# A change to a kernel

A Trainium2 kernel in raw Bass. Each change is traced through the code before it is run; then its result is given, and at the end why.

## The inputs

From the reference program:

~~~python
kernel_name = 'mk_gnn_preln_d2_gnn_r32_8db48f'
~~~

The reference program's inputs, by name, type and shape:

~~~text
x: float32 [625, 512]
src: int32 [10000]
dst: int32 [10000]
edge_type_3: int32 [10000]
node_type_3: int32 [625]
L0_gnn_W_rel: float32 [3, 512, 512]
L0_gnn_b_rel: float32 [3, 512]
L0_gnn_W_self: float32 [3, 512, 512]
L0_gnn_b_self: float32 [3, 512]
L1_gnn_W_qkv: float32 [1536, 512]
L1_gnn_b_qkv: float32 [1536]
L1_gnn_W_ff: float32 [512, 512]
L1_gnn_b_ff: float32 [512]
~~~

## The kernel

This version passes the check below. Parts that the changes do not touch are left out, as marked.

~~~python
from contextlib import ExitStack
import concourse.bass as bass
from concourse import mybir
F32 = mybir.dt.float32
F32R = mybir.dt.float32r
F16 = mybir.dt.float16
F8 = mybir.dt.float8e4
I32 = mybir.dt.int32
ALU = mybir.AluOpType
ACT = mybir.ActivationFunctionType
AX = mybir.AxisListType
P = 128
BIG = 1.0e30
EPS = 1e-5
EXACT16 = 2048
def gnn_kernel(nc, x_d, src_d, dst_d, etype_d, ntype_d, wrel_d, brel_d, wself_d, bself_d,
               wqkv_d, bqkv_d, wff_d, bff_d, out_d):
    N, D = x_d.shape
    E = src_d.shape[0]
    R = wrel_d.shape[0]
    T = wself_d.shape[0]
    DK = 64
    H = D // DK
    KD = D // P
    NT = -(-N // P)
    NP = NT * P
    LAST = N - (NT - 1) * P
    EVEN = LAST // 16 * 16
    EL = 125
    EC = E // EL
    WIN = 32
    NW = NP // WIN
    G = 6
    HALF = NP // 2
    NWT = R + T
    SCALE = float(DK) ** -0.5
    BG = 32
    BROWS = 2 * BG + R + T
    NS, NPR = 3, 6
    assert (N, D, E, R, T) == (625, 512, 10000, 3, 3) and EC * EL == E
    with ExitStack() as ctx:
        def sb(name, shape, dt):
            return ctx.enter_context(nc.sbuf_tensor(name, shape, dt))
        def sem(name):
            return ctx.enter_context(nc.semaphore(name))
        xs = sb("xs", [P, NT, D], F32)
        ident = sb("ident", [P, P], F32)
# ... lines 48 to 52 left out
        edges_i = sb("edges_i", [EC, 3, EL], I32)
        edge_keys = sb("edge_keys", [P, 2, 96], F32)
        ntype_i = sb("ntype_i", [NT, P], I32)
        ntype_f = sb("ntype_f", [NT, P], F32)
        type_mask = sb("type_mask", [P, NT, T], F32)
# ... lines 58 to 60 left out
        bqkv_r = sb("bqkv_r", [3 * KD, P], F32)
        bqk = sb("bqk", [P, 2 * KD], F32)
# ... lines 63 to 66 left out
        win_c = sb("win_c", [NW, 4], F32)
        bounds = sb("bounds", [1, 3, 32], I32)
        bounds_f = sb("bounds_f", [1, 4, 32], F32)
# ... lines 70 to 80 left out
        Z_BYTES = 2 * KD * NP * 4
        W_BYTES = 2 * KD * D * 4
        RAW_BYTES = KD * D * 4
        ctx.enter_context(nc.sbuf_tensor("arena", [P, 167936 // 4], F32))
        arena0 = nc.sbuf_base - 167936
        def place(name, offset, shape, dt):
            return nc.alloc_sbuf_tensor_at(name, shape, dt, offset=arena0 + offset)
        o_z1, o_z0 = 0, Z_BYTES
        o_w = 2 * Z_BYTES
        o_raw = o_w + 2 * W_BYTES
        o_r4 = o_raw + 2 * RAW_BYTES + 2048
# ... lines 92 to 97 left out
        h16 = place("h16", o_r4, [P, 2, NT, D], F16)
        adjT = place("adjT", o_r4 + 10240, [P, NT, R, NP], F16)
        adjT_res = place("adjT_res", o_r4 + 29440, [P, NT, R, NP], F8)
        src_hot = place("src_hot", o_r4 + 39040, [P, 2, G, NP], F16)
        dst_hot = place("dst_hot", o_r4 + 54400, [P, 2, G, R * WIN], F16)
        iota = place("iota", o_r4 + 56704, [P, R, NP], F16)
        mcount = place("mcount", o_r4 + 39040, [P, 2, 512], F32)
        edges_f = place("edges_f", o_r4 + 60544, [EC, 2, EL], F32)
        mlog = place("mlog", o_r4 + 43136, [P, 2, 512], F32)
        self_sum = place("self_sum", o_ss, [P, NT, D], F32)
        in0 = place("in0", o_z0, [P, NT, D], F32)
# ... lines 109 to 121 left out
        banks = ctx.enter_context(nc.psum_tensor("banks", [P, 8, 512], F32))
        s_fill = sem("s_fill")
        s_edges = sem("s_edges")
        s_nodes = sem("s_nodes")
# ... lines 126 to 131 left out
        s_keys = sem("s_keys")
        s_prep = sem("s_prep")
        s_chain = sem("s_chain")
        s_src = [sem("s_src0"), sem("s_src1")]
        s_dst = [sem("s_dst0"), sem("s_dst1")]
        s_slot = [sem("s_slot0"), sem("s_slot1")]
        s_win = sem("s_win")
        s_adj = sem("s_adj")
        s_res = sem("s_res")
# ... lines 141 to 188 left out
        def z_units(r):
            return [("z", r, dt, half) for dt in range(KD) for half in range(2)]
# ... lines 191 to 210 left out
        def bank(u):
            return banks[:, 5 + number[u] % 3, :]
        def used_weights(eng, q):
            if q < T:
                eng.wait_ge(s_unit, number[("self", q, NT - 1)] + 1)
            else:
                eng.wait_ge(s_gemm, q - T + 1)
# ... lines 218 to 220 left out
        def m_cols(part):
            return (0, 4 * P) if part == 0 else (4 * P, P)
        TURN, PV, RB, FF, FF_STEP = 3.2, 2.8, 10.8, 2.2, 0.3
# ... lines 224 to 238 left out
        KCOPY = [(a, hh) for a in range(KD) for hh in range(2)]
        KCOPY_DVE = [(a, 1) for a in range(KD - 2, KD)]
        KCOPY_POOL = [c for c in KCOPY if c not in KCOPY_DVE]
        def split_count(n):
            return 4 * min(n, KD) + 2 * max(n - KD, 0)
        WINDOW_CHUNKS, BOUNDS, EDGE_KEYS, MASKS, BIASES = 6, 9, 10, 16, 18
        BIASES_IN = 9 * 16
        b_raw = ybuf[0:BROWS, 0, :]
        block = ctx.enter_context(nc.Block())
        @block.sync
        def _(sp):
            for k, arr in ((1, dst_d), (2, etype_d), (0, src_d)):
                sp.dma_start(edges_i[:, k, :], arr.rearrange("(c p) -> c p", p=EL)).then_inc(s_edges, 16)
            sp.wait_ge(s_fill, 2)
            sp.dma_start(xs[:, 0:NT - 1, :], x_d[0:(NT - 1) * P, :].rearrange("(t p) d -> p t d", p=P)
                         ).then_inc(s_x, 16)
            sp.dma_start(xs[0:EVEN, NT - 1, :], x_d[(NT - 1) * P:(NT - 1) * P + EVEN, :]).then_inc(s_x, 16)
            sp.dma_start(xs[EVEN:LAST, NT - 1, :], x_d[(NT - 1) * P + EVEN:N, :]).then_inc(s_x, 16)
            sp.wait_ge(s_x, 48)
            for q in range(NWT + 4):
                if q >= 2 and q - 2 < NWT:
                    sp.wait_ge(s_wlo, KD * (q - 1))
                elif q >= 2:
                    sp.wait_ge(s_unit, number[("wt", q - 2 - NWT, KD - 1)] + 1)
                if q < T:
                    w = wself_d[q].rearrange("(k p) n -> p k n", p=P)
                elif q < NWT:
                    w = wrel_d[q - T].rearrange("(k p) n -> p k n", p=P)
                elif q < NWT + 3:
                    w = wqkv_d[(q - NWT) * D:(q - NWT + 1) * D, :].rearrange("(k p) n -> p k n", p=P)
                else:
                    w = wff_d.rearrange("(k p) n -> p k n", p=P)
                sp.dma_start(raw[q % 2][:], w).then_inc(s_raw[q % 2], 16)
            for it in range(NT):
                rows = P if it < NT - 1 else EVEN
                sp.wait_ge(s_fin, it + 1)
                sp.dma_start(out_d[it * P:it * P + rows, :], ybuf[0:rows, it % 2, :]).then_inc(s_out[it % 2], 16)
            it = NT - 1
            sp.dma_start(out_d[it * P + EVEN:N, :], ybuf[EVEN:LAST, it % 2, :]).then_inc(s_out[it % 2], 16)
            sp.wait_ge(s_out[0], 16 * (-(-NT // 2) + 1))
            sp.wait_ge(s_out[1], 16 * (NT // 2))
        @block.gpsimd
        def _(pool):
            nc.gpsimd.memset(ntype_i[:], 0).then_inc(s_fill, 1)
            nc.gpsimd.memset(xs[:, NT - 1, :], 0.0).then_inc(s_fill, 1)
            nc.gpsimd.memset(ident[:], 0.0).then_inc(s_fill, 1)
            pool.wait_ge(s_fill, 3)
            nc.gpsimd.affine_select(out=ident[:], in_=ident[:], compare_op=ALU.not_equal, fill=1.0, base=0,
                                    pattern=[[-1, P]], channel_multiplier=1).then_inc(s_fill, 1)
            nc.gpsimd.iota(win_iota[:], [[WIN, 2]], base=0, channel_multiplier=WIN,
                           allow_small_or_imprecise_dtypes=True).then_inc(s_fill, 1)
            nc.gpsimd.iota(c_iota[:, 0, :], [[1, EC]], base=1, channel_multiplier=0,
                           allow_small_or_imprecise_dtypes=True).then_inc(s_fill, 1)
            nc.gpsimd.iota(c_iota[:, 1, :], [[-1, EC]], base=EC, channel_multiplier=0,
                           allow_small_or_imprecise_dtypes=True).then_inc(s_fill, 1)
            nc.gpsimd.memset(edge_keys[:], -1.0).then_inc(s_fill, 1)
            nc.gpsimd.iota(iota[:], [[1, R * NP]], base=0, channel_multiplier=0,
                           allow_small_or_imprecise_dtypes=True).then_inc(s_fill, 1)
            pool.wait_ge(s_fill, 4)
            nc.gpsimd.tensor_copy(ident16[:], ident[:]).then_inc(s_fill, 1)
            nc.gpsimd.memset(sel6[:], 0.0).then_inc(s_fill, 1)
            nc.gpsimd.memset(mask6[:], 0.0).then_inc(s_fill, 1)
            nc.gpsimd.memset(eps_c[:], EPS).then_inc(s_fill, 1)
            pool.wait_ge(s_fill, 11)
            for r in range(R):
                nc.gpsimd.memset(sel6[:, r, r:BROWS:BG], 1.0).then_inc(s_fill, 1)
            def weights_lo(q, kt):
                pool.wait_ge(s_whi, q + 1)
                nc.gpsimd.tensor_tensor(w_hl[q % 2][:, 1, kt], raw[q % 2][:, kt],
                                        w_hl[q % 2][:, 0, kt].bitcast(F32), ALU.subtract).then_inc(s_wlo, 1)
            pieces = {0: [(0, 0), (0, 1)], 1: [(0, 2), (0, 3)]}
            for q, w0 in ((1, 2), (2, 6), (3, 11)):
                for kt in range(KD):
                    pieces[w0 + kt] = [(q, kt)]
            for w in range(NW):
                for q, kt in pieces.get(w, []):
                    weights_lo(q, kt)
                if 8 <= w < 8 + NT:
                    it = w - 8
                    pool.wait_ge(s_h16hi, it + 1)
                    nc.gpsimd.tensor_tensor(h16[:, 1, it, :], in0[:, it, :], h16[:, 0, it, :], ALU.subtract
                                            ).then_inc(s_h16lo, 1)
# ... lines 321 to 331 left out
            for it in range(NT):
                pool.wait_ge(s_bias, BIASES_IN)
                pool.wait_ge(s_y, it + 1)
                nc.gpsimd.tensor_tensor(xs[:, it, :], xs[:, it, :], bff_rows[:], ALU.add).then_inc(s_xb, 1)
            pool.wait_ge(s_xb, NT)
            for n, (a, hh) in enumerate(KCOPY_POOL):
                pool.wait_ge(s_qk, split_count(a + 1))
                if n:
                    pool.wait_ge(s_kcl, n)
                me, other = 64 * hh, 64 - 64 * hh
                nc.gpsimd.tensor_copy(k_lo[other:other + 64, 2 * a + hh, :],
                                      k_lo[me:me + 64, 2 * a + hh, :].bitcast(F32)).then_inc(s_kcl, 1)
            pool.wait_ge(s_kcl, len(KCOPY_POOL))
            for n in range(NT * KD):
                it, a = divmod(n, KD)
                pool.wait_ge(s_mhi, n + 1)
                nc.gpsimd.tensor_tensor(msgT[:, it % 2, 1, a], msg_f[:, a], msgT[:, it % 2, 0, a].bitcast(F32),
                                        ALU.subtract).then_inc(s_mlo, 1)
        @block.scalar
        def _(act):
            act.wait_ge(s_fill, 1)
            act.dma_start(ntype_i[0:NT - 1, :], ntype_d[0:(NT - 1) * P].rearrange("(t p) -> t p", p=P)
                          ).then_inc(s_nodes, 16)
            act.dma_start(ntype_i[NT - 1:NT, 0:LAST], ntype_d[(NT - 1) * P:N].rearrange("(t p) -> t p", t=1)
                          ).then_inc(s_nodes, 16)
            act.dma_start(bqkv_r[:], bqkv_d.rearrange("(o p) -> o p", p=P)).then_inc(s_bias, 16)
            act.wait_ge(s_b0, 1)
            for g in range(3):
                act.dma_start(b_raw[g * BG:g * BG + R, :], brel_d).then_inc(s_bias, 16)
                act.dma_start(b_raw[g * BG + R:g * BG + R + T, :], bself_d).then_inc(s_bias, 16)
            def weights_hi(q):
                act.wait_ge(s_raw[q % 2], 16 * (q // 2 + 1))
                if q >= 2:
                    used_weights(act, q - 2)
                nc.scalar.activation(w_hl[q % 2][:, 0], raw[q % 2][:], ACT.Copy).then_inc(s_whi, 1)
            def standard_deviation(layer, t0, t1, count):
                act.wait_ge(s_var, count)
                nc.scalar.activation(rstd[:, layer, t0:t1, 0], mv[:, layer, t0:t1, 1], ACT.Sqrt,
                                     bias=eps_c[:]).then_inc(s_std, 1)
            def store_window(w):
                act.wait_ge(s_win, w + 1)
                nc.scalar.activation(adjT[:, :, :, w * WIN:(w + 1) * WIN],
                                     banks[:, w % 2, 0:NT * R * WIN].rearrange("p (t r i) -> p t r i", t=NT, r=R),
                                     ACT.Copy).then_inc(s_adj, 1)
            act.wait_ge(s_fill, 16)
            nc.scalar.activation(warm[:, 0:1], eps_c[:], ACT.Sqrt)
            store_window(0)
            standard_deviation(0, 0, NT, 1)
            store_window(1)
            act.wait_ge(s_factor, 1)
            def rows0(it):
                nc.scalar.activation(in0[:, it, :], xs[:, it, :], ACT.Relu, bias=shift[:, 0, it:it + 1],
                                     scale=rstd[:, 0, it, 1:2]).then_inc(s_y0, 1)
            def h16_hi(it):
                act.wait_ge(s_y0, it + 1)
                nc.scalar.activation(h16[:, 0, it, :], in0[:, it, :], ACT.Copy).then_inc(s_h16hi, 1)
# ... lines 388 to 515 left out
        def _(dve):
            links = [0]
            def chain(ins):
                links[0] += 1
                ins.then_inc(s_chain, 1)
                dve.wait_ge(s_chain, links[0])
            nc.vector.memset(b_raw, 0.0).then_inc(s_b0, 1)
            dve.wait_ge(s_edges, 48)
            nc.vector.tensor_reduce(chunk_mm[:, 0:1], edges_i[:, 1, :], AX.X, ALU.min).then_inc(s_keys, 1)
            nc.vector.tensor_reduce(chunk_mm[:, 1:2], edges_i[:, 1, :], AX.X, ALU.max).then_inc(s_keys, 1)
            nc.vector.tensor_copy(edges_f[:, 0, :], edges_i[:, 0, :]).then_inc(s_keys, 1)
            nc.vector.scalar_tensor_tensor(out=edges_f[:, 1, :], in0=edges_i[:, 2, :], scalar=float(NP),
                                           in1=edges_i[:, 1, :], op0=ALU.mult, op1=ALU.add).then_inc(s_keys, 1)
            dve.wait_ge(s_nodes, 32)
            nc.vector.tensor_copy(ntype_f[:], ntype_i[:]).then_inc(s_keys, 1)
            def statistics(layer, it):
                chain(nc.vector.bn_stats(stats[:, it, :], xs[:, it, :]))
                return nc.vector.bn_aggr(mv[:, layer, it, :], stats[:, it, :])
            dve.wait_ge(s_fill, 8)
            dve.wait_ge(s_prep, 1)
            low = banks[0:NW, 2, 0:EC]
            high = banks[0:NW, 2, EC:2 * EC]
# ... lines 538 to 544 left out
            chain(nc.vector.tensor_scalar(win_c[:, 0:1], win_c[:, 0:1], -1.0, float(EC), ALU.mult, ALU.add))
            nc.vector.tensor_scalar(win_c[:, 2:3], win_c[:, 0:1], float(EC - 1), None, ALU.min
                                    ).then_inc(s_keys, 1)
            dve.wait_ge(s_prep, 2)
            brow = banks[0:1, 3, 0:2 * NW]
            chain(nc.vector.tensor_copy(bounds_f[:, 0:2, 0:NW], brow.rearrange("p (b w) -> p b w", b=2)))
            chain(nc.vector.scalar_tensor_tensor(out=bounds_f[:, 2, 0:NW], in0=bounds_f[:, 0, 0:NW], scalar=1.0,
                                                 in1=bounds_f[:, 1, 0:NW], op0=ALU.add, op1=ALU.max))
            chain(nc.vector.tensor_tensor(bounds_f[:, 3, 0:NW], bounds_f[:, 2, 0:NW], bounds_f[:, 0, 0:NW],
                                          ALU.subtract))
            chain(nc.vector.tensor_reduce(bounds_f[:, 3, 31:32], bounds_f[:, 3, 0:NW], AX.X, ALU.max))
            nc.vector.tensor_copy(bounds[:, 0, 0:NW], bounds_f[:, 0, 0:NW]).then_inc(s_keys, 1)
            nc.vector.tensor_copy(bounds[:, 1, 0:NW], bounds_f[:, 2, 0:NW]).then_inc(s_keys, 1)
            nc.vector.tensor_copy(bounds[:, 2, 0:1], bounds_f[:, 3, 31:32]).then_inc(s_keys, 1)
            dve.wait_ge(s_prep, 3)
            nc.vector.tensor_copy(edge_keys[0:EL, :, 0:EC], banks[0:EL, 4, 0:2 * EC].rearrange("p (k c) -> p k c", k=2)
                                  ).then_inc(s_keys, 1)
            dve.wait_ge(s_keys, BOUNDS)
            lo = load_bounds(dve, nc, bounds, 0, NW, EC)
            asked = [dve.alloc_register(name=f"asked_dve_{i}") for i in range(2)]
            for par in range(2):
                dve.reg_mov(asked[par], G // 2)
            def masks():
                for t in range(T):
                    nc.vector.tensor_scalar(type_mask[:, :, t], banks[:, 4, 160:160 + NT], float(t), None,
                                            ALU.is_equal).then_inc(s_keys, 1)
                dve.wait_ge(s_fill, 16)
                dve.wait_ge(s_keys, MASKS - 3)
                for g in range(3):
                    nc.vector.tensor_copy(mask6[:, :, g * BG + R:g * BG + R + T], type_mask[:]
                                          ).then_inc(s_keys, 1)
            def biases():
                dve.wait_ge(s_prep, 4)
                nc.vector.tensor_copy(bqk[:, 0:KD], banks[:, 2, 176 + KD:176 + 2 * KD]).then_inc(s_keys, 1)
                nc.vector.tensor_scalar(bqk[:, KD:2 * KD], banks[:, 2, 176:176 + KD], -SCALE, None, ALU.mult
                                        ).then_inc(s_keys, 1)
            def factors(layer, t0, t1):
                chain(nc.vector.reciprocal(rstd[:, layer, t0:t1, 1], rstd[:, layer, t0:t1, 0]))
                nc.vector.scalar_tensor_tensor(out=shift[:, layer, t0:t1], in0=mv[:, layer, t0:t1, 0], scalar=-1.0,
                                               in1=rstd[:, layer, t0:t1, 1], op0=ALU.mult, op1=ALU.mult
                                               ).then_inc(s_factor, 1)
            def hot_group(w, c, ks=range(G)):
                par = w % 2
                for k in ks:
                    if k % (G // 2) == 0:
                        dve.wait_ge(s_slot[par], dve.snap(asked[par], min_val=1, max_val=1 << 20))
                        dve.reg_add(asked[par], asked[par], G // 2)
                        g, n = slice(k, k + G // 2), G // 2
                        nc.vector.tensor_tensor(
                            dst_hot[:, par, g].rearrange("p g (r i) -> p g r i", r=R),
                            iota[:, :, w * WIN:(w + 1) * WIN].unsqueeze(1).broadcast_to([P, n, R, WIN]),
                            edge_keys[:, 1, bass.ds(c + k, n)].unsqueeze(2).unsqueeze(3)
                            .broadcast_to([P, n, R, WIN]), ALU.is_equal).then_inc(s_dst[par], n)
                    nc.vector.tensor_scalar(src_hot[:, par, k, :], iota[:, 0, :],
                                            edge_keys[:, 0, bass.ds(c + k, 1)], None, ALU.is_equal
                                            ).then_inc(s_src[par], 1)
            def further_groups(w):
                with dve.If(hi[w] > lo[w] + G):
                    with dve.Fori(lo[w] + G, hi[w], G) as c:
                        hot_group(w, c)
            def residual(w):
                dve.wait_ge(s_adj, w + 1)
                with dve.If(widest > EXACT16 // EL):
                    nc.vector.tensor_tensor(
                        adjT_res[:, :, :, w * WIN:(w + 1) * WIN],
                        banks[:, w % 2, 0:NT * R * WIN].rearrange("p (t r i) -> p t r i", t=NT, r=R),
                        adjT[:, :, :, w * WIN:(w + 1) * WIN], ALU.subtract, saturate=False)
                nc.vector.engine_nop().then_inc(s_res, 1)
# ... lines 613 to 675 left out
            def split_q(a):
                f = qk_f[:, (KD + a) % 2, :]
                for hh in range(2):
                    me, other = 64 * hh, 64 - 64 * hh
                    dve.wait_ge(s_qhi, 2 * a + hh + 1)
                    nc.vector.tensor_tensor(q_st[other:other + 64, 2 * a + hh, :], f[me:me + 64],
                                            q_st[me:me + 64, 2 * a + hh, :].bitcast(F32), ALU.subtract
                                            ).then_inc(s_qk, 1)
# ... lines 684 to 696 left out
                        dve.wait_ge(s_qk, 4 * a + hh + 3)
                        nc.vector.tensor_copy(k_lo[other:other + 64, 2 * a + hh, :],
                                              k_lo[me:me + 64, 2 * a + hh, :].bitcast(F32)).then_inc(s_kcd, 1)
            dve.wait_ge(s_keys, EDGE_KEYS)
            dve.wait_ge(s_fill, 9)
            hot_group(0, lo[0])
            hot_group(1, lo[1])
            hi = load_bounds(dve, nc, bounds, 1, NW, EC)
            widest = dve.value_load(bounds[0:1, 2, 0:1], min_val=1, max_val=EC)
            for w in range(NW):
                further_groups(w)
                if w < NW - 2:
                    hot_group(w + 2, lo[w + 2])
                if w == 0:
                    dve.wait_ge(s_x, 48)
                    for it in range(NT):
                        ins = nc.vector.bn_stats(stats[:, it, :], xs[:, it, :])
                    chain(ins)
                    for it in range(NT):
                        ins = nc.vector.bn_aggr(mv[:, 0, it, :], stats[:, it, :])
                    ins.then_inc(s_var, 1)
                    masks()
                if w == 1:
                    dve.wait_ge(s_std, 1)
                    factors(0, 0, NT)
                if w == 8:
                    biases()
                if w == 10:
                    dve.wait_ge(s_bhi, 1)
                    nc.vector.tensor_tensor(bhl[BG:BG + R + T, :], b_raw[BG:BG + R + T, :],
                                            bhl[BG:BG + R + T, :].bitcast(F32), ALU.subtract).then_inc(s_blo, 1)
                residual(w)
                for u in side[w]:
# ... lines 730 to 792 left out
        def _(pe):
            mm = nc.tensor.matmul
            PASSES = ((0, 0), (0, 1), (1, 0))
            pe.wait_ge(s_fill, 4)
            pe.wait_ge(s_keys, 2)
            for k in range(2):
                ins = mm(banks[0:NW, 2, k * EC:(k + 1) * EC], chunk_mm[:, k:k + 1].broadcast_to([EC, NW]),
                         ident[0:EC, 0:EC], start=(k == 0), stop=True, skip_group_check=True)
            ins.then_inc(s_prep, 1)
            pe.wait_ge(s_keys, WINDOW_CHUNKS)
            for k, col in enumerate((2, 1)):
                ins = mm(banks[0:1, 3, k * NW:(k + 1) * NW], win_c[:, col:col + 1], ident[0:NW, 0:NW],
                         start=(k == 0), stop=True, skip_group_check=True)
            ins.then_inc(s_prep, 1)
            for k in range(2):
                nc.tensor.transpose(banks[0:EL, 4, k * EC:(k + 1) * EC], edges_f[:, k, :], ident[0:EC, 0:EC])
            nc.tensor.transpose(banks[:, 4, 160:160 + NT], ntype_f[:], ident[0:NT, 0:NT]).then_inc(s_prep, 1)
            pe.wait_ge(s_keys, BOUNDS)
            pe.wait_ge(s_fill, 16)
            lo = load_bounds(pe, nc, bounds, 0, NW, EC)
            hi = load_bounds(pe, nc, bounds, 1, NW, EC)
            widest = pe.value_load(bounds[0:1, 2, 0:1], min_val=1, max_val=EC)
            filled = [pe.alloc_register(name=f"filled_pe_{i}") for i in range(2)]
            for par in range(2):
                pe.sem_inc(s_slot[par], G)
                pe.reg_mov(filled[par], G // 2)
            def turn(w, first):
                par = w % 2
                for k in range(G):
                    if k % (G // 2) == 0:
                        count = pe.snap(filled[par], min_val=1, max_val=1 << 20)
                        pe.wait_ge(s_src[par], count)
                        pe.wait_ge(s_dst[par], count)
                        pe.reg_add(filled[par], filled[par], G // 2)
                    for jt in range(NT):
                        ins = mm(banks[:, w % 2, jt * R * WIN:(jt + 1) * R * WIN],
                                 src_hot[:, par, k, jt * P:(jt + 1) * P], dst_hot[:, par, k, :],
                                 start=(first and k == 0 and jt == 0), stop=True, skip_group_check=True)
                    ins.then_inc(s_slot[par], 1)
            def window(w):
                if w >= 2:
                    pe.wait_ge(s_res, w - 1)
                turn(w, True)
                with pe.If(hi[w] > lo[w] + G):
                    with pe.Fori(lo[w] + G, hi[w], G):
                        turn(w, False)
                mm(banks[:, w % 2, 500:501], ident16[:], ident16[:, 0:1], start=False, stop=True,
                   skip_group_check=True).then_inc(s_win, 1)
            def adjacency_of(half):
                pe.wait_ge(s_adj, NW // 2 * (half + 1))
                pe.wait_ge(s_res, NW // 2 * (half + 1))
            def take_bank(u):
                if number[u] >= 3:
                    pe.wait_ge(s_ufree, number[u] - 2)
            def unit(u):
# ... lines 848 to 867 left out
                elif kind == "cnt":
                    half = u[1]
                    cols = slice(half * HALF, (half + 1) * HALF)
                    adjacency_of(half)
                    if half == 0:
                        pe.wait_ge(s_keys, MASKS)
                        pe.wait_ge(s_fill, 16)
                    for it in range(NT):
                        a, z = max(it * P, half * HALF), min((it + 1) * P, (half + 1) * HALF)
                        if a < z:
# ... lines 878 to 897 left out
                    def add(adj, pick, start, stop):
                        for n, (p, jt) in enumerate(pick):
                            ins = mm(b[:, 0:HALF], h16[:, p, jt, feats], adj[:, jt, r, cols],
                                     start=(start and n == 0), stop=(stop and n == len(pick) - 1),
                                     skip_group_check=True)
                        return ins
# ... lines 904 to 911 left out
                    def add(adj, pick, start, stop):
                        for n, (r, jt) in enumerate(pick):
                            rows = (jt - tiles[0]) * P
                            ins = mm(b[:, rows:rows + P], adj[:, jt, r, it * P:(it + 1) * P], ident16[:],
                                     start=(start and n == 0), stop=(stop and n == len(pick) - 1),
                                     skip_group_check=True)
                        return ins
# ... lines 919 to 944 left out
                ins.then_inc(s_unit, 1)
            def gemm(to, lhs, it, weights, c0, cn, start=True):
                n = 0
                for kt in range(KD):
                    for pl, pw in PASSES:
                        ins = mm(to, lhs[:, pl, kt, it * P:(it + 1) * P], weights[:, pw, kt, c0:c0 + cn],
                                 start=(start and n == 0), stop=(n == 3 * KD - 1), skip_group_check=True)
                        n += 1
                return ins
            for w in range(NW):
                window(w)
                for u in side[w]:
                    unit(u)
                if w == 6:
                    pe.wait_ge(s_bias, BIASES_IN)
                    nc.tensor.transpose(banks[:, 2, 176:176 + 3 * KD], bqkv_r[:], ident[0:3 * KD, 0:3 * KD]
                                        ).then_inc(s_prep, 1)
            for u in schedule:
                if u[0] in ("sum", "ln"):
# ... lines 964 to 1047 left out
def load_bounds(eng, nc, bounds, row, nw, last):
    _, values = nc.values_load_multi_w_load_instructions(
        bounds[0:1, row, 0:nw], engines=(eng.engine,), min_val=0, max_val=last,
        skip_runtime_bounds_check_because="the vector engine clamped them")
    return values
INPUTS = ["x", "src", "dst", "edge_type_3", "node_type_3", "L0_gnn_W_rel", "L0_gnn_b_rel", "L0_gnn_W_self",
          "L0_gnn_b_self", "L1_gnn_W_qkv", "L1_gnn_b_qkv", "L1_gnn_W_ff", "L1_gnn_b_ff"]
def kernel(**inputs):
# ... lines 1056 to 1060 left out
    for name in INPUTS:
        a = np.ascontiguousarray(inputs[name])
        arrays[f"in_{name}_dram"] = a
        args.append(nc.dram_tensor(f"in_{name}_dram", a.shape, mybir.dt.from_np(a.dtype), kind="ExternalInput").ap())
    shape = inputs["x"].shape
    args.append(nc.dram_tensor("out_0_dram", shape, F32, kind="ExternalOutput").ap())
# ... lines 1067 to 1070 left out
~~~

## The check

Each version is built for the chip and then run in the instruction-level simulator with its race detector on. The run must end, and the outputs must be finite and agree with the reference within bounds. A version can fail by a data race, a semaphore race, a deadlock, NaN or inf, wrong values, a read of memory that it has not written, or a refusal by the build. The simulator fills memory that was never written with NaN and refuses most reads of bytes that still belong to an earlier tile. The race detector takes semaphore waits and drains, with what follows from them, as order. Queue order serves between TensorE's matmuls and transposes, except in the row-tile case below; on another engine it does not order a compute instruction's write after an earlier compute instruction's read, whatever the distance. It also counts as data races, when nothing orders them, two engines on one PSUM bank and 32-partition quadrant, reads included; two matmuls from different row tiles of one tiling mode into one bank and quadrant; and two Pool instructions in which different Q7 cores both read or both write the same 16 partitions, the cores being counted from each operand's start partition. A wait on an engine's compute instruction covers its earlier compute instructions. Most reads of SBUF or PSUM bytes last written under another tensor's name are refused, padding included.

## Change 1, to the kernel above

~~~diff
--- before.py
+++ after.py
@@ -30,9 +30,10 @@
     EC = E // EL
     WIN = 32
     NW = NP // WIN
-    G = 6
+    G, F = 5, 3
     HALF = NP // 2
     NWT = R + T
+    KEYS = NT * R * WIN
     SCALE = float(DK) ** -0.5
     BG = 32
     BROWS = 2 * BG + R + T
@@ -98,11 +99,17 @@
         h16 = place("h16", o_r4, [P, 2, NT, D], F16)
         adjT = place("adjT", o_r4 + 10240, [P, NT, R, NP], F16)
         adjT_res = place("adjT_res", o_r4 + 29440, [P, NT, R, NP], F8)
-        src_hot = place("src_hot", o_r4 + 39040, [P, 2, G, NP], F16)
-        dst_hot = place("dst_hot", o_r4 + 54400, [P, 2, G, R * WIN], F16)
-        iota = place("iota", o_r4 + 56704, [P, R, NP], F16)
+        key_hot = place("key_hot", o_r4 + 39040, [P, 2, G, KEYS], F16)
+        row_hot = place("row_hot", o_r4 + 48640, [P, 2, G, P], F16)
+        further_key = place("further_key", o_r4 + 51200, [P, F, KEYS], F16)
+        further_row = place("further_row", o_r4 + 54080, [P, F, P], F16)
+        iota = place("iota", o_r4 + 54848, [P, KEYS], F16)
+        picked = place("picked", o_r4 + 55808, [P, 2, NW * G], F32)
+        pick = place("pick", o_r4 + 56640, [EC, NW, G], F32)
+        pick_iota = place("pick_iota", o_r4 + 57088, [EC, NW, G], F32)
+        tiles_i = place("tiles_i", o_r4 + 57536, [EC, 2, EL], I32)
         mcount = place("mcount", o_r4 + 39040, [P, 2, 512], F32)
-        edges_f = place("edges_f", o_r4 + 60544, [EC, 2, EL], F32)
+        edges_f = place("edges_f", o_r4 + 58624, [EC, 3, EL], F32)
         mlog = place("mlog", o_r4 + 43136, [P, 2, 512], F32)
         self_sum = place("self_sum", o_ss, [P, NT, D], F32)
         in0 = place("in0", o_z0, [P, NT, D], F32)
@@ -132,9 +139,11 @@
         s_keys = sem("s_keys")
         s_prep = sem("s_prep")
         s_chain = sem("s_chain")
-        s_src = [sem("s_src0"), sem("s_src1")]
-        s_dst = [sem("s_dst0"), sem("s_dst1")]
-        s_slot = [sem("s_slot0"), sem("s_slot1")]
+        s_dst = sem("s_dst")
+        s_hot = sem("s_hot")
+        s_slot = sem("s_slot")
+        s_further = sem("s_further")
+        s_taken = sem("s_taken")
         s_win = sem("s_win")
         s_adj = sem("s_adj")
         s_res = sem("s_res")
@@ -241,14 +250,14 @@
         KCOPY_POOL = [c for c in KCOPY if c not in KCOPY_DVE]
         def split_count(n):
             return 4 * min(n, KD) + 2 * max(n - KD, 0)
-        WINDOW_CHUNKS, BOUNDS, EDGE_KEYS, MASKS, BIASES = 6, 9, 10, 16, 18
+        WINDOW_CHUNKS, PICK, PICKED, BOUNDS, EDGE_KEYS, NODE_TYPES, MASKS, BIASES = 3, 6, 7, 10, 11, 12, 18, 20
         BIASES_IN = 9 * 16
         b_raw = ybuf[0:BROWS, 0, :]
         block = ctx.enter_context(nc.Block())
         @block.sync
         def _(sp):
-            for k, arr in ((1, dst_d), (2, etype_d), (0, src_d)):
-                sp.dma_start(edges_i[:, k, :], arr.rearrange("(c p) -> c p", p=EL)).then_inc(s_edges, 16)
+            sp.dma_start(edges_i[:, 1, :], dst_d.rearrange("(c p) -> c p", p=EL)).then_inc(s_dst, 16)
+            sp.dma_start(edges_i[:, 0, :], src_d.rearrange("(c p) -> c p", p=EL)).then_inc(s_edges, 16)
             sp.wait_ge(s_fill, 2)
             sp.dma_start(xs[:, 0:NT - 1, :], x_d[0:(NT - 1) * P, :].rearrange("(t p) d -> p t d", p=P)
                          ).then_inc(s_x, 16)
@@ -291,15 +300,18 @@
                            allow_small_or_imprecise_dtypes=True).then_inc(s_fill, 1)
             nc.gpsimd.iota(c_iota[:, 1, :], [[-1, EC]], base=EC, channel_multiplier=0,
                            allow_small_or_imprecise_dtypes=True).then_inc(s_fill, 1)
-            nc.gpsimd.memset(edge_keys[:], -1.0).then_inc(s_fill, 1)
-            nc.gpsimd.iota(iota[:], [[1, R * NP]], base=0, channel_multiplier=0,
+            nc.gpsimd.iota(pick_iota[:], [[0, NW], [-1, G]], base=0, channel_multiplier=1,
                            allow_small_or_imprecise_dtypes=True).then_inc(s_fill, 1)
+            nc.gpsimd.memset(picked[:], 0.0).then_inc(s_fill, 1)
+            nc.gpsimd.iota(iota[:], [[1, KEYS]], base=1, channel_multiplier=0,
+                           allow_small_or_imprecise_dtypes=True).then_inc(s_fill, 1)
+            nc.gpsimd.memset(edge_keys[:], 0.0).then_inc(s_fill, 1)
             pool.wait_ge(s_fill, 4)
             nc.gpsimd.tensor_copy(ident16[:], ident[:]).then_inc(s_fill, 1)
             nc.gpsimd.memset(sel6[:], 0.0).then_inc(s_fill, 1)
             nc.gpsimd.memset(mask6[:], 0.0).then_inc(s_fill, 1)
             nc.gpsimd.memset(eps_c[:], EPS).then_inc(s_fill, 1)
-            pool.wait_ge(s_fill, 11)
+            pool.wait_ge(s_fill, 13)
             for r in range(R):
                 nc.gpsimd.memset(sel6[:, r, r:BROWS:BG], 1.0).then_inc(s_fill, 1)
             def weights_lo(q, kt):
@@ -349,6 +361,7 @@
                                         ALU.subtract).then_inc(s_mlo, 1)
         @block.scalar
         def _(act):
+            act.dma_start(edges_i[:, 2, :], etype_d.rearrange("(c p) -> c p", p=EL)).then_inc(s_edges, 16)
             act.wait_ge(s_fill, 1)
             act.dma_start(ntype_i[0:NT - 1, :], ntype_d[0:(NT - 1) * P].rearrange("(t p) -> t p", p=P)
                           ).then_inc(s_nodes, 16)
@@ -373,7 +386,7 @@
                 nc.scalar.activation(adjT[:, :, :, w * WIN:(w + 1) * WIN],
                                      banks[:, w % 2, 0:NT * R * WIN].rearrange("p (t r i) -> p t r i", t=NT, r=R),
                                      ACT.Copy).then_inc(s_adj, 1)
-            act.wait_ge(s_fill, 16)
+            act.wait_ge(s_fill, 18)
             nc.scalar.activation(warm[:, 0:1], eps_c[:], ACT.Sqrt)
             store_window(0)
             standard_deviation(0, 0, NT, 1)
@@ -520,18 +533,20 @@
                 ins.then_inc(s_chain, 1)
                 dve.wait_ge(s_chain, links[0])
             nc.vector.memset(b_raw, 0.0).then_inc(s_b0, 1)
-            dve.wait_ge(s_edges, 48)
+            dve.wait_ge(s_dst, 16)
             nc.vector.tensor_reduce(chunk_mm[:, 0:1], edges_i[:, 1, :], AX.X, ALU.min).then_inc(s_keys, 1)
             nc.vector.tensor_reduce(chunk_mm[:, 1:2], edges_i[:, 1, :], AX.X, ALU.max).then_inc(s_keys, 1)
-            nc.vector.tensor_copy(edges_f[:, 0, :], edges_i[:, 0, :]).then_inc(s_keys, 1)
-            nc.vector.scalar_tensor_tensor(out=edges_f[:, 1, :], in0=edges_i[:, 2, :], scalar=float(NP),
-                                           in1=edges_i[:, 1, :], op0=ALU.mult, op1=ALU.add).then_inc(s_keys, 1)
-            dve.wait_ge(s_nodes, 32)
-            nc.vector.tensor_copy(ntype_f[:], ntype_i[:]).then_inc(s_keys, 1)
+            nc.vector.tensor_scalar(tiles_i[:, 1, :], edges_i[:, 1, :], 5, None, ALU.arith_shift_right)
+            dve.wait_ge(s_edges, 32)
+            chain(nc.vector.tensor_scalar(tiles_i[:, 0, :], edges_i[:, 0, :], 7, None, ALU.arith_shift_right))
+            nc.vector.scalar_tensor_tensor(out=edges_f[:, 1, :], in0=tiles_i[:, 1, :], scalar=float(KEYS - WIN),
+                                           in1=edges_i[:, 1, :], op0=ALU.mult, op1=ALU.add)
+            chain(nc.vector.scalar_tensor_tensor(out=edges_f[:, 2, :], in0=tiles_i[:, 0, :], scalar=float(R),
+                                                 in1=edges_i[:, 2, :], op0=ALU.mult, op1=ALU.add))
             def statistics(layer, it):
                 chain(nc.vector.bn_stats(stats[:, it, :], xs[:, it, :]))
                 return nc.vector.bn_aggr(mv[:, layer, it, :], stats[:, it, :])
-            dve.wait_ge(s_fill, 8)
+            dve.wait_ge(s_fill, 9)
             dve.wait_ge(s_prep, 1)
             low = banks[0:NW, 2, 0:EC]
             high = banks[0:NW, 2, EC:2 * EC]
@@ -545,36 +560,47 @@
             chain(nc.vector.tensor_scalar(win_c[:, 0:1], win_c[:, 0:1], -1.0, float(EC), ALU.mult, ALU.add))
             nc.vector.tensor_scalar(win_c[:, 2:3], win_c[:, 0:1], float(EC - 1), None, ALU.min
                                     ).then_inc(s_keys, 1)
+            chain(nc.vector.scalar_tensor_tensor(out=edges_f[:, 1, :], in0=edges_f[:, 2, :], scalar=float(WIN),
+                                                 in1=edges_f[:, 1, :], op0=ALU.mult, op1=ALU.add))
+            nc.vector.scalar_tensor_tensor(out=edges_f[:, 0, :], in0=tiles_i[:, 0, :], scalar=-float(P),
+                                           in1=edges_i[:, 0, :], op0=ALU.mult, op1=ALU.add).then_inc(s_keys, 1)
+            nc.vector.tensor_scalar(edges_f[:, 1, :], edges_f[:, 1, :], 1.0, None, ALU.add).then_inc(s_keys, 1)
             dve.wait_ge(s_prep, 2)
-            brow = banks[0:1, 3, 0:2 * NW]
-            chain(nc.vector.tensor_copy(bounds_f[:, 0:2, 0:NW], brow.rearrange("p (b w) -> p b w", b=2)))
-            chain(nc.vector.scalar_tensor_tensor(out=bounds_f[:, 2, 0:NW], in0=bounds_f[:, 0, 0:NW], scalar=1.0,
-                                                 in1=bounds_f[:, 1, 0:NW], op0=ALU.add, op1=ALU.max))
-            chain(nc.vector.tensor_tensor(bounds_f[:, 3, 0:NW], bounds_f[:, 2, 0:NW], bounds_f[:, 0, 0:NW],
-                                          ALU.subtract))
-            chain(nc.vector.tensor_reduce(bounds_f[:, 3, 31:32], bounds_f[:, 3, 0:NW], AX.X, ALU.max))
-            nc.vector.tensor_copy(bounds[:, 0, 0:NW], bounds_f[:, 0, 0:NW]).then_inc(s_keys, 1)
-            nc.vector.tensor_copy(bounds[:, 1, 0:NW], bounds_f[:, 2, 0:NW]).then_inc(s_keys, 1)
-            nc.vector.tensor_copy(bounds[:, 2, 0:1], bounds_f[:, 3, 31:32]).then_inc(s_keys, 1)
+            nc.vector.tensor_tensor(pick[:], pick_iota[:],
+                                    banks[0:EC, 3, 64:64 + NW].unsqueeze(2).broadcast_to([EC, NW, G]),
+                                    ALU.is_equal).then_inc(s_keys, 1)
             dve.wait_ge(s_prep, 3)
-            nc.vector.tensor_copy(edge_keys[0:EL, :, 0:EC], banks[0:EL, 4, 0:2 * EC].rearrange("p (k c) -> p k c", k=2)
+            nc.vector.tensor_copy(picked[0:EL], banks[0:EL, 4, 0:2 * NW * G].rearrange("p (k c) -> p k c", k=2)
                                   ).then_inc(s_keys, 1)
-            dve.wait_ge(s_keys, BOUNDS)
-            lo = load_bounds(dve, nc, bounds, 0, NW, EC)
-            asked = [dve.alloc_register(name=f"asked_dve_{i}") for i in range(2)]
-            for par in range(2):
-                dve.reg_mov(asked[par], G // 2)
+            def window_bounds():
+                dve.wait_ge(s_prep, 4)
+                brow = banks[0:1, 3, 0:2 * NW]
+                chain(nc.vector.tensor_copy(bounds_f[:, 0:2, 0:NW], brow.rearrange("p (b w) -> p b w", b=2)))
+                chain(nc.vector.scalar_tensor_tensor(out=bounds_f[:, 2, 0:NW], in0=bounds_f[:, 0, 0:NW], scalar=1.0,
+                                                     in1=bounds_f[:, 1, 0:NW], op0=ALU.add, op1=ALU.max))
+                chain(nc.vector.tensor_tensor(bounds_f[:, 3, 0:NW], bounds_f[:, 2, 0:NW], bounds_f[:, 0, 0:NW],
+                                              ALU.subtract))
+                chain(nc.vector.tensor_reduce(bounds_f[:, 3, NW:NW + 1], bounds_f[:, 3, 0:NW], AX.X, ALU.max))
+                nc.vector.tensor_copy(bounds[:, 2, 0:NW + 1], bounds_f[:, 3, 0:NW + 1]).then_inc(s_keys, 1)
+                nc.vector.tensor_copy(bounds[:, 0, 0:NW], bounds_f[:, 0, 0:NW]).then_inc(s_keys, 1)
+                nc.vector.tensor_copy(bounds[:, 1, 0:NW], bounds_f[:, 2, 0:NW]).then_inc(s_keys, 1)
+            def chunk_keys():
+                nc.vector.tensor_copy(edge_keys[0:EL, :, 0:EC], banks[0:EL, 4, 200:200 + 2 * EC]
+                                      .rearrange("p (k c) -> p k c", k=2)).then_inc(s_keys, 1)
+                dve.wait_ge(s_nodes, 32)
+                nc.vector.tensor_copy(ntype_f[:], ntype_i[:]).then_inc(s_keys, 1)
             def masks():
+                dve.wait_ge(s_prep, 5)
                 for t in range(T):
-                    nc.vector.tensor_scalar(type_mask[:, :, t], banks[:, 4, 160:160 + NT], float(t), None,
+                    nc.vector.tensor_scalar(type_mask[:, :, t], banks[:, 4, 400:400 + NT], float(t), None,
                                             ALU.is_equal).then_inc(s_keys, 1)
-                dve.wait_ge(s_fill, 16)
+                dve.wait_ge(s_fill, 18)
                 dve.wait_ge(s_keys, MASKS - 3)
                 for g in range(3):
                     nc.vector.tensor_copy(mask6[:, :, g * BG + R:g * BG + R + T], type_mask[:]
                                           ).then_inc(s_keys, 1)
             def biases():
-                dve.wait_ge(s_prep, 4)
+                dve.wait_ge(s_prep, 6)
                 nc.vector.tensor_copy(bqk[:, 0:KD], banks[:, 2, 176 + KD:176 + 2 * KD]).then_inc(s_keys, 1)
                 nc.vector.tensor_scalar(bqk[:, KD:2 * KD], banks[:, 2, 176:176 + KD], -SCALE, None, ALU.mult
                                         ).then_inc(s_keys, 1)
@@ -583,25 +609,25 @@
                 nc.vector.scalar_tensor_tensor(out=shift[:, layer, t0:t1], in0=mv[:, layer, t0:t1, 0], scalar=-1.0,
                                                in1=rstd[:, layer, t0:t1, 1], op0=ALU.mult, op1=ALU.mult
                                                ).then_inc(s_factor, 1)
-            def hot_group(w, c, ks=range(G)):
+            def one_hots(to_row, to_key, row, key, w):
+                nc.vector.tensor_scalar(to_row, iota[:, 0:P], -1.0, row, ALU.add, ALU.is_equal)
+                return nc.vector.tensor_scalar(to_key, iota[:], float(KEYS * w), key, ALU.add, ALU.is_equal)
+            def hot_group(w):
                 par = w % 2
-                for k in ks:
-                    if k % (G // 2) == 0:
-                        dve.wait_ge(s_slot[par], dve.snap(asked[par], min_val=1, max_val=1 << 20))
-                        dve.reg_add(asked[par], asked[par], G // 2)
-                        g, n = slice(k, k + G // 2), G // 2
-                        nc.vector.tensor_tensor(
-                            dst_hot[:, par, g].rearrange("p g (r i) -> p g r i", r=R),
-                            iota[:, :, w * WIN:(w + 1) * WIN].unsqueeze(1).broadcast_to([P, n, R, WIN]),
-                            edge_keys[:, 1, bass.ds(c + k, n)].unsqueeze(2).unsqueeze(3)
-                            .broadcast_to([P, n, R, WIN]), ALU.is_equal).then_inc(s_dst[par], n)
-                    nc.vector.tensor_scalar(src_hot[:, par, k, :], iota[:, 0, :],
-                                            edge_keys[:, 0, bass.ds(c + k, 1)], None, ALU.is_equal
-                                            ).then_inc(s_src[par], 1)
+                if w >= 2:
+                    dve.wait_ge(s_slot, G * (w - 1))
+                for k in range(G):
+                    n = w * G + k
+                    one_hots(row_hot[:, par, k, :], key_hot[:, par, k, :], picked[:, 0, n:n + 1],
+                             picked[:, 1, n:n + 1], w).then_inc(s_hot, 1)
             def further_groups(w):
                 with dve.If(hi[w] > lo[w] + G):
-                    with dve.Fori(lo[w] + G, hi[w], G) as c:
-                        hot_group(w, c)
+                    with dve.Fori(lo[w] + G, hi[w], F) as c:
+                        dve.wait_ge(s_taken, dve.snap(asked, min_val=1, max_val=1 << 20))
+                        dve.reg_add(asked, asked, F)
+                        for k in range(F):
+                            one_hots(further_row[:, k, :], further_key[:, k, :], edge_keys[:, 0, bass.ds(c + k, 1)],
+                                     edge_keys[:, 1, bass.ds(c + k, 1)], w).then_inc(s_further, 1)
             def residual(w):
                 dve.wait_ge(s_adj, w + 1)
                 with dve.If(widest > EXACT16 // EL):
@@ -697,16 +723,22 @@
                         dve.wait_ge(s_qk, 4 * a + hh + 3)
                         nc.vector.tensor_copy(k_lo[other:other + 64, 2 * a + hh, :],
                                               k_lo[me:me + 64, 2 * a + hh, :].bitcast(F32)).then_inc(s_kcd, 1)
+            dve.wait_ge(s_keys, PICKED)
+            dve.wait_ge(s_fill, 11)
+            hot_group(0)
+            window_bounds()
+            hot_group(1)
+            chunk_keys()
             dve.wait_ge(s_keys, EDGE_KEYS)
-            dve.wait_ge(s_fill, 9)
-            hot_group(0, lo[0])
-            hot_group(1, lo[1])
+            lo = load_bounds(dve, nc, bounds, 0, NW, EC)
             hi = load_bounds(dve, nc, bounds, 1, NW, EC)
-            widest = dve.value_load(bounds[0:1, 2, 0:1], min_val=1, max_val=EC)
+            widest = dve.value_load(bounds[0:1, 2, NW:NW + 1], min_val=1, max_val=EC)
+            asked = dve.alloc_register(name="asked_dve")
+            dve.reg_mov(asked, F)
             for w in range(NW):
                 further_groups(w)
                 if w < NW - 2:
-                    hot_group(w + 2, lo[w + 2])
+                    hot_group(w + 2)
                 if w == 0:
                     dve.wait_ge(s_x, 48)
                     for it in range(NT):
@@ -715,6 +747,7 @@
                     for it in range(NT):
                         ins = nc.vector.bn_aggr(mv[:, 0, it, :], stats[:, it, :])
                     ins.then_inc(s_var, 1)
+                if w == 4:
                     masks()
                 if w == 1:
                     dve.wait_ge(s_std, 1)
@@ -800,42 +833,47 @@
                          ident[0:EC, 0:EC], start=(k == 0), stop=True, skip_group_check=True)
             ins.then_inc(s_prep, 1)
             pe.wait_ge(s_keys, WINDOW_CHUNKS)
+            mm(banks[0:EC, 3, 64:64 + NW], win_c[:, 2:3].broadcast_to([NW, EC]), ident[0:NW, 0:NW], start=True,
+               stop=True, skip_group_check=True).then_inc(s_prep, 1)
+            pe.wait_ge(s_keys, PICK)
+            for k in range(2):
+                ins = mm(banks[0:EL, 4, k * NW * G:(k + 1) * NW * G], edges_f[:, k, :],
+                         pick[:].rearrange("c w k -> c (w k)"), start=(k == 0), stop=True, skip_group_check=True)
+            ins.then_inc(s_prep, 1)
             for k, col in enumerate((2, 1)):
-                ins = mm(banks[0:1, 3, k * NW:(k + 1) * NW], win_c[:, col:col + 1], ident[0:NW, 0:NW],
-                         start=(k == 0), stop=True, skip_group_check=True)
+                mm(banks[0:1, 3, k * NW:(k + 1) * NW], win_c[:, col:col + 1], ident[0:NW, 0:NW],
+                   start=(k == 0), stop=True, skip_group_check=True)
+            for k in range(2):
+                ins = nc.tensor.transpose(banks[0:EL, 4, 200 + k * EC:200 + (k + 1) * EC], edges_f[:, k, :],
+                                          ident[0:EC, 0:EC])
             ins.then_inc(s_prep, 1)
-            for k in range(2):
-                nc.tensor.transpose(banks[0:EL, 4, k * EC:(k + 1) * EC], edges_f[:, k, :], ident[0:EC, 0:EC])
-            nc.tensor.transpose(banks[:, 4, 160:160 + NT], ntype_f[:], ident[0:NT, 0:NT]).then_inc(s_prep, 1)
-            pe.wait_ge(s_keys, BOUNDS)
-            pe.wait_ge(s_fill, 16)
-            lo = load_bounds(pe, nc, bounds, 0, NW, EC)
-            hi = load_bounds(pe, nc, bounds, 1, NW, EC)
-            widest = pe.value_load(bounds[0:1, 2, 0:1], min_val=1, max_val=EC)
-            filled = [pe.alloc_register(name=f"filled_pe_{i}") for i in range(2)]
-            for par in range(2):
-                pe.sem_inc(s_slot[par], G)
-                pe.reg_mov(filled[par], G // 2)
-            def turn(w, first):
-                par = w % 2
-                for k in range(G):
-                    if k % (G // 2) == 0:
-                        count = pe.snap(filled[par], min_val=1, max_val=1 << 20)
-                        pe.wait_ge(s_src[par], count)
-                        pe.wait_ge(s_dst[par], count)
-                        pe.reg_add(filled[par], filled[par], G // 2)
-                    for jt in range(NT):
-                        ins = mm(banks[:, w % 2, jt * R * WIN:(jt + 1) * R * WIN],
-                                 src_hot[:, par, k, jt * P:(jt + 1) * P], dst_hot[:, par, k, :],
-                                 start=(first and k == 0 and jt == 0), stop=True, skip_group_check=True)
-                    ins.then_inc(s_slot[par], 1)
-            def window(w):
+            pe.sem_inc(s_taken, F)
+            filled = pe.alloc_register(name="filled_pe")
+            pe.reg_mov(filled, F)
+            def first_chunks(w):
                 if w >= 2:
                     pe.wait_ge(s_res, w - 1)
-                turn(w, True)
-                with pe.If(hi[w] > lo[w] + G):
-                    with pe.Fori(lo[w] + G, hi[w], G):
-                        turn(w, False)
+                for k in range(G):
+                    pe.wait_ge(s_hot, w * G + k + 1)
+                    mm(banks[:, w % 2, 0:KEYS], row_hot[:, w % 2, k, :], key_hot[:, w % 2, k, :],
+                       start=(k == 0), stop=True, skip_group_check=True).then_inc(s_slot, 1)
+            first_chunks(0)
+            pe.wait_ge(s_keys, BOUNDS)
+            pe.wait_ge(s_fill, 18)
+            _, counts = nc.values_load_multi_w_load_instructions(
+                bounds[0:1, 2, 0:NW + 1], engines=(pe.engine,), min_val=0, max_val=EC,
+                skip_runtime_bounds_check_because="the vector engine clamped them")
+            widest = counts[NW]
+            def window(w):
+                if w:
+                    first_chunks(w)
+                with pe.If(counts[w] > G):
+                    with pe.Fori(G, counts[w], F):
+                        pe.wait_ge(s_further, pe.snap(filled, min_val=1, max_val=1 << 20))
+                        pe.reg_add(filled, filled, F)
+                        for k in range(F):
+                            mm(banks[:, w % 2, 0:KEYS], further_row[:, k, :], further_key[:, k, :],
+                               start=False, stop=True, skip_group_check=True).then_inc(s_taken, 1)
                 mm(banks[:, w % 2, 500:501], ident16[:], ident16[:, 0:1], start=False, stop=True,
                    skip_group_check=True).then_inc(s_win, 1)
             def adjacency_of(half):
@@ -871,7 +909,7 @@
                     adjacency_of(half)
                     if half == 0:
                         pe.wait_ge(s_keys, MASKS)
-                        pe.wait_ge(s_fill, 16)
+                        pe.wait_ge(s_fill, 18)
                     for it in range(NT):
                         a, z = max(it * P, half * HALF), min((it + 1) * P, (half + 1) * HALF)
                         if a < z:
@@ -955,6 +993,9 @@
                 window(w)
                 for u in side[w]:
                     unit(u)
+                if w == 1:
+                    pe.wait_ge(s_keys, NODE_TYPES)
+                    nc.tensor.transpose(banks[:, 4, 400:400 + NT], ntype_f[:], ident[0:NT, 0:NT]).then_inc(s_prep, 1)
                 if w == 6:
                     pe.wait_ge(s_bias, BIASES_IN)
                     nc.tensor.transpose(banks[:, 2, 176:176 + 3 * KD], bqkv_r[:], ident[0:3 * KD, 0:3 * KD]
~~~

### Trace

**Step 1. The diff in order.**
- Constants: `G, F = 5, 3` and `KEYS = NT*R*WIN = 480`, with NT=5, NW=20, EC=80, EL=125.
- Arena: `key_hot`, `row_hot`, `further_key`, `further_row`, `iota`, `picked`, `pick`, `pick_iota`, `tiles_i` and `edges_f` are laid out from `o_r4 + 39040`.
- Semaphores: `s_src`, the paired `s_dst` and the paired `s_slot` go; single `s_dst`, `s_hot`, `s_slot`, `s_further`, `s_taken` come. The `s_keys` constants are renumbered.
- SP loads dst on `s_dst` and src on `s_edges`; ACT loads etype on `s_edges`.
- Pool: new `pick_iota`, a memset of `picked`, a shifted `iota`, a zeroed `edge_keys`; the final `s_fill` is 18.
- VectorE: keys are built from shifts, `pick` reads bank 3, `picked` reads bank 4, `window_bounds` reads bank 3, `chunk_keys` reads bank 4; `masks` moves to w==4.
- PE: a broadcast matmul to bank 3, selecting matmuls to bank 4 columns 0:200, bounds to bank 3, transposes to bank 4 columns 200:360, node types to bank 4 columns 400:405 after window 1; the window loops are rewritten.

**Step 2. Arena bytes.** `key_hot` takes 2·5·480·2 = 9600, so 39040 ends at 48640. `row_hot` takes 2560 to 51200, `further_key` 2880 to 54080, `further_row` 768 to 54848, `iota` 960 to 55808. `picked` takes 800 to 56608 (next 56640), `pick` 400 to 57040 (next 57088), `pick_iota` 400 to 57488 (next 57536), `tiles_i` 1000 to 58536 (next 58624), `edges_f` 1500 to 60124. The old end was 61544. No overlap among these, and the total shrinks.

**Step 3. Key arithmetic.** `edges_f[1]` is 448·(dst>>5) + dst, then plus 32·(3·(src>>7)+etype), then plus 1. With dst = 32w+i this is 480w + 96·jt + 32·r + i + 1. `iota` holds 1..480, exact in fp16, and `one_hots` adds 480w before the comparison, so column 96·jt+32·r+i is hit, which matches the `(t r i)` view in `store_window`. `edges_f[0]` is src − 128·(src>>7), compared with `iota − 1` over 0..127. Empty slots and partitions 125 to 127 have key 0, while the compared value is at least 1, so they match nothing. Correct values.

**Step 4. Same-engine hazards in the key build.** `tiles_i[:, 1]` is unchained, but the next `chain(...)` on `tiles_i[:, 0]` covers earlier VectorE work. `edges_f[:, 1]` is covered by the chain on `edges_f[:, 2]`. The in-place add of 1.0 follows the chained update of the same row. The edge reads wait for `s_dst` 16 and `s_edges` 32, the full counts of the DMAs on each. Ordered.

**Step 5. `s_fill`.** ntype 1, xs 2, ident 3, select 4, win_iota 5, c_iota 6 and 7, pick_iota 8, picked 9, iota 10, edge_keys 11, ident16 12, sel6 13, mask6 14, eps 15, three sel6 writes 18. VectorE waits 9 before `pick` and `picked`, and 11 before the first one-hot; Pool waits 13 before rewriting `sel6`. Each wait reaches its producer.

**Step 6. `s_keys`.** min 1, max 2, win_c 3 (`WINDOW_CHUNKS`), rows 4, keys 5, pick 6 (`PICK`), picked 7 (`PICKED`), bounds 8 to 10 (`BOUNDS`), edge_keys 11, ntype_f 12, type masks 13 to 15, mask6 16 to 18, biases 19 and 20. The old total of 6 at `WINDOW_CHUNKS` shows that omitted lines 538 to 544 add none. All constants agree.

**Step 7. `s_prep` and banks 3 and 4 at the start.** Does each PE write to a bank wait for the VectorE read of that bank?
- Prep 2: PE writes bank 3 columns 64:84. VectorE reads them in `pick` and raises `s_keys` to 6.
- PE executes `pe.wait_ge(s_keys, PICK)`, value 6. Its later bank 3 bounds matmuls are therefore after that read.
- PE writes bank 4 columns 0:200 with two matmuls on partitions 0:125; the second raises `s_prep` to 3.
- VectorE executes `dve.wait_ge(s_prep, 3)` and then `nc.vector.tensor_copy(picked[0:EL], banks[0:EL, 4, 0:2 * NW * G]...)`, which raises `s_keys` to 7.
- Meanwhile PE goes on from its third prep increment: two tiny matmuls to bank 3, then `nc.tensor.transpose(banks[0:EL, 4, 200 + k * EC:...], edges_f[:, k, :], ...)` for k = 0 and 1.

Between that increment and the transposes there is no `pe.wait_ge` at all. PE's last wait was for `s_keys` 6, while the `picked` copy gives 7. PE first waits for a later value in `first_chunks(0)`, through `s_hot`, after the transposes. The VectorE read does not wait for prep 4 either.

So a VectorE read of bank 4, partitions 0:125, and PE writes of bank 4, partitions 0:125, have no order. The columns are disjoint, yet that does not help: the Trainium skill's PSUM page says that two engines on one bank and quadrant collide even at disjoint columns, and the check counts this as a data race. The old code raised its bank 4 signal only after all three transposes, so it had no such overlap.

**Step 8. Could something indirect order it?** `ident` and `edges_f` are inputs ready by `s_keys` 5, before PE's wait, so the transposes are free to go. No row-tile or queue rule applies across two engines. Tiny bank 3 matmuls separate them only in time. The race stands on every run.

**Step 9. Remaining places.** The node-type transpose to bank 4 waits `NODE_TYPES` = 12, after `edge_keys` is read at 11, so that one is ordered. `hot_group(2)` waits `s_slot` ≥ 5, the last value of window 0; window 19 waits 90, the total through window 17. The further loop starts with `s_taken` = 3 from `sem_inc` and `asked` = 3; PE waits `s_further` 3, and both advance by 3 per trip. VectorE runs from lo+5 to hi by 3 and PE from 5 to hi−lo by 3: equal trips. The highest index c+2 is at most 81, below 96. PE reads `bounds` row 2 at 0:21 after `BOUNDS`. All close.

**Step 10. `masks` at w==4.** It waits prep 5, given by PE after window 1, so no visible cycle. Whether a unit reads `type_mask` before window 4 depends on omitted lines 141 to 188 and 613 to 675.

**Step 11. Weighing.** The build has nothing visible to refuse, and the arithmetic, counters and space hold. The unordered bank 4 pair of step 7, `picked` copy against edge-key transposes, is met at the start of the run and does not depend on data. The forecast is a data race through a PSUM bank conflict.

Verdict before the run: it fails with a data race (chance of passing: 4 in 100).

### Result

The version failed with a data race.

~~~text
PsumBankConflict: PSUM bank conflict (core 0): DVE READ(banks) and the earlier PE WRITE(banks) both use PSUM bank 4, partitions 0-31, and nothing orders them: the earlier instruction is PE instruction #9 and engine DVE is only synchronized with PE instructions through #5.
Prior Instruction I-3290 :  PE Matmult out=[dt.float32@banks_set+2328:[[4096, 125], [1, 80]]] in=[dt.float32@ident_set:[[128, 80], [1, 80]], dt.float32@edges_f_70_set+125:[[375, 80], [1, 125]]] start_tensor_calc=True stop_tensor_calc=True is_transpose=True tile_size=(128, 128) tile_position=(0, 0)  update:S[s_prep]++1
Current Instruction I-920 : DVE TensorCopy wait:S[s_prep]>=3 out=[dt.float32@picked_65_set:[[200, 125], [1, 200]]] in=[dt.float32@banks_set+2048:[[4096, 125], [1, 200]]]  update:S[s_keys]++1
~~~

## Trying a fix

Step 7 found it: PE instruction #9 is the k = 1 transpose (offset 2328, column 280 of bank 4), while the `picked` copy (2048, columns 0:200) has waited only for #5, the second selecting matmul, through `s_prep` 3. PE needs `PICKED` before its transposes.

~~~diff
--- before.py
+++ after.py
@@ -844,4 +844,5 @@
                 mm(banks[0:1, 3, k * NW:(k + 1) * NW], win_c[:, col:col + 1], ident[0:NW, 0:NW],
                    start=(k == 0), stop=True, skip_group_check=True)
+            pe.wait_ge(s_keys, PICKED)
             for k in range(2):
                 ins = nc.tensor.transpose(banks[0:EL, 4, 200 + k * EC:200 + (k + 1) * EC], edges_f[:, k, :],
~~~

`s_keys` 7 comes from the `picked` copy, which needs only `s_prep` 3, already given, so the wait closes the pair without a cycle. Later `s_keys` increments follow `s_prep` 4, hence follow the wait. Bank 3 is already guarded by `PICK`, and the node-type transpose by `NODE_TYPES`. No count or space changes. The remaining risk is a hidden fault in left-out units, the later `masks` or reused arena bytes. Chance of passing: 86 in 100.

The patched version passed the check.

The pass confirms that waiting for `PICKED` orders the `picked` copy before both edge-key transposes, with no deadlock; the patched version was not run on a chip. The patch cures the fault and keeps the whole change. It gives up only the chance for those two transposes to run beside the `picked` copy. The bounds matmuls into bank 3 still go ahead of the wait, and no other printed place needs the same mend.

## Why change 1 failed

The deciding rule is in the stated check and in the Trainium skill's PSUM page: two engines on one bank and quadrant conflict, disjoint columns included. Before change 1 all three bank 4 transposes came before the single `s_prep` increment that the read awaited.

A chip could go wrong too: the skill records a TensorE write against a VectorE read raising `PSUM_COLLISION`, with mostly wrong data read, when the two overlap in time.

The trace in hindsight. The forecast was right, and step 7 decided it. Step 8 rightly found nothing indirect that orders the pair. Recounted, these hold: the arena ends at 60124, `s_fill` at 18, `s_keys` at 20, the `s_slot` wait is 90 for window 19, and the highest index is 81. Step 6 inferred from the old total that the omitted lines 538 to 544 add no `s_keys` increment, a sound inference. Step 10 left the `type_mask` readers open because they are omitted; the patched version keeps `masks()` at window 4 and passes, so the simulator has no objection there.

To carry over. When a shared signal is split so that a reader starts after part of a PSUM bank is filled, check that every later TensorE write to that bank and quadrant is ordered against the read, even at disjoint columns: either the write waits for the reader, or the reader waits for that write too.
